# A change to a kernel

A Trainium2 kernel in raw Bass. Each change is traced through the code before it is run; then its result is given, and at the end why.

## The inputs

From the reference program:

~~~python
kernel_name = 'mk_adaln_d1_jaxref_r8_ed8d82'
~~~

The reference program's inputs, by name, type and shape:

~~~text
L0_attn_x: float32 [1, 1024, 256]
L0_attn_Wq: float32 [256, 256]
L0_attn_bq: float32 [256]
L0_attn_Wk: float32 [256, 256]
L0_attn_bk: float32 [256]
L0_attn_Wv: float32 [256, 256]
L0_attn_bv: float32 [256]
L0_attn_Wo: float32 [256, 256]
L0_attn_bo: float32 [256]
L0_attn_slopes: float32 [16]
L0_ffn_router_w: float32 [16, 256]
L0_ffn_expert_bias: float32 [16]
L0_ffn_gate_proj: float32 [16, 256, 224]
L0_ffn_up_proj: float32 [16, 256, 224]
L0_ffn_down_proj: float32 [16, 224, 256]
L0_c: float32 [1, 256]
L0_wmod: float32 [256, 1536]
~~~

## The kernel

This version passes the check below. Parts that the changes do not touch are left out, as marked.

~~~python
from contextlib import ExitStack
import numpy as np
import concourse.bass as bass
from concourse import mybir
F32 = mybir.dt.float32
BF16 = mybir.dt.bfloat16
U32 = mybir.dt.uint32
I32 = mybir.dt.int32
ALU = mybir.AluOpType
ACT = mybir.ActivationFunctionType
AX_X = mybir.AxisListType.X
P = 128
T = 1024
NT = T // P
E = 256
KE = E // P
H = 16
D = E // H
G = 4
QG = T // G
H_LOOP = 14
N_SUM = H_LOOP * NT
CH = 512
NCH = T // CH
TC = CH // P
NU = NCH * NT
LN_EPS = 1e-5
GATE_MIN = 0.25
HT = P // D
Q_PARTS = (0, 1, 0, 1, 2, 0)
K_PARTS = (0, 0, 1, 1, 0, 2)
R_MX = 4 * D
R_QK = 6 * D
# ... lines 34 to 38 left out
SLOTS = 2
# ... lines 40 to 42 left out
N_PROJ = {(-2, 1): 2, (-2, 2): 2, (-2, 3): 2, (-1, 0): 2}
NX = 16
TOPK = 4
INTER = 224
IH = INTER // 2
WARM_LOAD = 14
WARM_GATHER = 10
NTAB = 48
OWN_DVE = (0, 2, 4, 6)
# ... lines 52 to 57 stand in the diff
    i = np.arange(P)[:, None]
    dist = -np.abs(i - (np.arange(W_DIST)[None, :] - DIST0)).astype(np.float32)
    c = (np.arange(P) % NT)[:, None]
    j = np.arange(T)[None, :]
    same = (j // P) == c
    alibi_key = np.where(same, 0, -np.abs(j - P * c)).astype(np.float32)
    alibi_sign = np.sign(np.arange(NT)[None, :] - c).astype(np.float32)
    pick = np.zeros((P, G * (D + 1)), np.float32)
    for g in range(G):
        for d in range(D + 1):
            pick[32 * g + d, (D + 1) * g + d] = 1.0
    t = np.arange(T)
    rows = [((t // P) % TC == k) * 1.0 for k in range(TC)]
    qrows = np.stack(rows * 3 + [r * (t % P) for r in rows] * 3)
    return {
        "ident": np.eye(P, dtype=np.float32),
        "dist": dist,
        "alibi_key": alibi_key,
        "alibi_sign": alibi_sign,
# ... lines 77 to 85 stand in the diff
def on_partitions(ap, n):
    return bass.AP(ap.tensor, ap.offset, [[0, n]] + [list(a) for a in ap.ap])
def adaln_block(nc, a, out):
    with ExitStack() as ctx:
        def sb(name, shape, dt=F32):
            return ctx.enter_context(nc.sbuf_tensor(name, shape, dt))
        def sem(name):
            return ctx.enter_context(nc.semaphore(name))
        def dram(name, shape, dt):
            return nc.dram_tensor(name, shape, dt, kind="Internal").ap()
        q_rows = dram("q_rows", [H, 6 * D, T], BF16)
        k_rows = dram("k_rows", [H, 6 * D, T], BF16)
        al_rows = dram("al_rows", [6, H * NT, T], BF16)
        os_rows = dram("os_rows", [H_LOOP, 2 * D, T], F32)
        inv_rows = dram("inv_rows", [H_LOOP, T], F32)
        xn_rows = dram("xn_rows", [T, E], F32)
        z_rows = dram("z_rows", [TOPK * T, E], F32)
        w_gu = sb("w_gu", [P, NX, KE, 2 * INTER])
        w_dn = sb("w_dn", [P, NX, 2, E])
        flat_gu = w_gu[:].rearrange("p x k n -> p (x k n)")
        flat_dn = w_dn[:].rearrange("p x k n -> p (x k n)")
        def carver(flat):
            used = [0]
            def carve(shape, dt=F32):
                n = int(np.prod(shape[1:])) * (1 if dt in (F32, U32, I32) else 2) // (1 if dt in (F32, U32, I32) else 4)
# ... lines 111 to 131 left out
        rw_raw = early([NX, E])
        x_sb = sb("x_sb", [P, NT, E])
        hT = sb("hT", [P, KE, T])
        wo_sb = sb("wo_sb", [P, KE, E])
        cond = sb("cond", [P, KE])
        cond_silu = sb("cond_silu", [P, KE])
        cond_bc = sb("cond_bc", [P, KE, P])
        modc = sb("modc", [P, 4, KE])
        gates = sb("gates", [P, 2, E])
        qk_bias = sb("qk_bias", [P, 2, KE])
        q_bias_s = sb("q_bias_s", [P, KE])
# ... lines 143 to 154 stand in the diff
        mv = sb("mv", [P, NT, 2])
        std = sb("std", [P, NT])
        rstd = sb("rstd", [P, NT])
        al_sign = sb("al_sign", [P, NT])
        sign_part = sb("sign_part", [P, 3, NT], BF16)
        v_all = sb("v_all", [P, NT, E])
        q_st = sb("q_st", [P, SLOTS, T], BF16)
        k_st = sb("k_st", [P, NCH, SLOTS, T], BF16)
        qx = sb("qx", [P, 2, T], BF16)
        kx = sb("kx", [P, 2, CH], BF16)
        v_st = sb("v_st", [P, 2, NT, 32])
        bias_t = sb("bias_t", [P, 2, W_DIST])
# ... lines 167 to 171 left out
        probs = sb("probs", [P, 4, T])
        o_sb = sb("o_sb", [P, 2, QG])
        rsum = sb("rsum", [P, 2, G])
        attn_l = sb("attn_l", [P, 2, G, 2 * D])
        sum_c = sb("sum_c", [N_SUM, P])
        attT = sb("attT", [P, KE, T])
        inv = hT
        al_rest = attT[:, 0, :]
        xn = v_all
# ... lines 181 to 193 stand in the diff
        over = late([P, NX, NT])
        n_tiles = late([P, NX])
        ends = late([P, NX])
        starts = late([P, NX])
        pos = late([P, NT, TOPK])
# ... lines 199 to 209 stand in the diff
        exp_i = late([1, NTAB], I32)
        late = carver(probs[:].rearrange("p s n -> p (s n)"))
        xg = late([P, 4, E])
        xT = late([P, 2, KE, P])
        silu = late([P, 2, INTER])
        hid = late([P, 2, INTER])
        hidT = late([P, 2, 2, P])
# ... lines 217 to 224 stand in the diff
        z_sb += [v_all[:, TC * n:TC * n + TC, :].rearrange("p t e -> p (t e)") for n in range(2)]
        z_sb = [z.rearrange("p (j e) -> p j e", j=TOPK) for z in z_sb]
        ps = ctx.enter_context(nc.psum_tensor("ps", [P, 8, CH], F32))
        pick = route[:, 0:G * (D + 1)]
        ps_max = [ps[:, 2 * b:2 * b + 2, :] for b in range(2)]
        ps_st = [ps[:, 4 + b, :] for b in range(3)]
        ps_o = ps[:, 7, 0:QG]
        ps_m = ps[0:NT, 7, QG:QG + P]
        ps_ot = ps[:, 0, 0:2 * G * (D + 1)].rearrange("p (b g d) -> p b g d", b=2, g=G)
        ps_turn = [ps[P - 2 * D:P, 4 + n, :] for n in range(2)]
# ... lines 235 to 254 left out
        act_evac = sem("act_evac")
# ... lines 256 to 289 left out
        pv_done = sem("pv_done")
# ... lines 291 to 308 left out
        w_done = sem("w_done")
        y1_ready = sem("y1_ready")
        x2_done = sem("x2_done")
        var2_done = sem("var2_done")
        stats_done = sem("stats_done")
        std2_done = sem("std2_done")
        rstd2_done = sem("rstd2_done")
        xn_done = [sem("xn_done0"), sem("xn_done1")]
        xn_stored = sem("xn_stored")
# ... lines 318 to 329 stand in the diff
        tab_parts = sem("tab_parts")
        tab_done = sem("tab_done")
        gathered = [sem(f"gathered{s}") for s in range(4)]
        xgT_ready = sem("xgT_ready")
        xT_act = sem("xT_act")
        xT_dve = sem("xT_dve")
        gu_ready = sem("gu_ready")
        silu2_done = sem("silu2_done")
        hid_done = sem("hid_done")
        hidT_ready = sem("hidT_ready")
        hidT_evac = sem("hidT_evac")
        y_ready = sem("y_ready")
# ... lines 342 to 349 left out
        WQ, WK, MODA, XT, Q0, K0, WV, WO, MODB, GATE, V0, Q1, K1 = 0, 1, 2, 3, 7, 9, 11, 12, 13, 14, 15, 19, 21
        N_GROUPS = 23
        emptied_by = (["dve"] * 3 + ["act", "dve"] * 2 + ["act"] * 16)
        bank_of = [0, 1, 2, 3, 4, 5, 6, 7, 2, 3, 4, 5, 6, 2, 3, 4, 5, 6, 7, 4, 5, 6, 4]
        def count(group, engine):
            return sum(e == engine for e in emptied_by[:group + 1])
        def wait_emptied(eng, group):
            s = dve_evac if emptied_by[group] == "dve" else act_evac
# ... lines 358 to 362 left out
        def steps(step):
            for c in range(-2, H):
                step(c)
        def maxima(c, p):
            g, q = (c + 1, 6) if p == 0 else (c + 2, 2 * p - 2)
            return (g, q) if 0 <= g < H else None
        def own_unit(j):
            return NCH * j + j // TC
# ... lines 371 to 378 left out
        def store_term(eng, w, f, first, last, g):
            rows, part = ((q_rows, Q_PARTS[g]), (k_rows, K_PARTS[g]))[w]
            return eng.dma_start(rows[first:last, D * g:D * g + D, :],
                                 qk_part[D * first - P * f:D * last - P * f, w, f, part, :])
        @block.sync
        def _(sp):
# ... lines 385 to 388 left out
            sp.dma_start(ident[:], a["ident"]).then_inc(ident_in, 16)
# ... lines 390 to 400 left out
            sp.dma_start(q_st[R_QK:R_QK + R_AL], a["query_rows"].bitcast(BF16).unsqueeze(1).broadcast_to([R_AL, SLOTS, T])).then_inc(rows_in, 16)
            sp.dma_start(k_st[R_QK + R_AL:R_ALL].rearrange("p c s n -> p (c s) n"),
                         a["one_rows"].bitcast(BF16).unsqueeze(1).broadcast_to([R_M, NCH * SLOTS, T])).then_inc(rows_in, 16)
            def store_head(h, w):
                rows, p0 = (q_rows, k_rows)[w], D * h
                for k in range(2):
                    src = (qk_part[p0:p0 + D, 0, 0, 0:2, :] if w == 0 else
                           qk_part[p0:p0 + D, 1, 0, k:k + 1, :].broadcast_to([D, 2, T]))
                    sp.dma_start(rows[h, 2 * D * k:2 * D * k + 2 * D, :].rearrange("(g r) t -> r g t", g=2),
# ... lines 410 to 419 left out
            def load_st(h):
                s = h % SLOTS
                sp.dma_start(q_st[0:R_QK, s, :], q_rows[h]).then_inc(st_in[s], 16)
                for ch in range(NCH):
                    sp.dma_start(k_st[0:R_QK, ch, s, :], k_rows[h]).then_inc(st_in[s], 16)
            def load_al(h):
                s = h % SLOTS
                for ch in range(NCH):
                    sp.dma_start(k_st[R_QK:R_QK + R_AL, ch, s, :],
# ... lines 429 to 447 left out
            def store_o(h):
                sp.wait_ge(o_evac, h + 1)
                sp.dma_start(os_rows[h].rearrange("r (g n) -> g r n", g=G), o_sb[:, h % 2, :]).then_inc(o_stored[h % 2], 16)
            def place_rows(g):
                sp.wait_ge(m_done, g + 1)
                for r in range(R_M):
                    to = R_QK + R_AL + r
                    sp.dma_start(q_st[to:to + 1, g % SLOTS, :].rearrange("p (i x) -> p i x", i=NT),
                                 m_row[:, r, :]).then_inc(m_in, 16)
            def step(c):
                if c == H - 2:
                    store_o(c - 1)
                if 2 <= c + 1 < H:
# ... lines 461 to 469 left out
                if 0 <= c + 1 < H:
                    place_rows(c + 1)
                if 2 <= c + 3 < H:
                    if c == -1:
                        sp.wait_ge(qk_terms, 16 * 8)
                    if c + 3 == HT:
                        sp.wait_ge(qk_stored[2], 16 * 12)
                    sp.wait_ge(max_used, NT * c + 2 * NT)
                    load_max(c + 3)
                if c == -1:
# ... lines 480 to 485 stand in the diff
                             xn[:, TC * hf:TC * hf + TC, :]).then_inc(xn_stored, 16)
            for s in range(4):
                sp.wait_ge(scattered[s], 16 * len(range(s, MAX_TILES, 4)))
            for t in range(NT):
                sp.dma_start(z_sb[t], z_rows.rearrange("(j t p) e -> p t j e", p=P, j=TOPK)[:, t]).then_inc(z_in[t], 16)
            for t in range(NT):
                if t in SUM_DVE:
                    sp.wait_ge(acc_done, SUM_DVE.index(t) + 1)
# ... lines 494 to 498 left out
        def _(act):
# ... lines 500 to 513 left out
            for ch in range(NCH):
                g = XT + KE * ch
                act.wait_ge(pe_group, g + 1)
                act.activation(hT[:, 0, CH * ch:CH * ch + CH], ps[:, bank_of[g], :], ACT.Identity,
                               bias=modc[:, 0, 0:1], scale=modc[:, 1, 0:1]).then_inc(act_evac, 1)
            def evac_qk(n, g, w, f, ch):
# ... lines 520 to 523 left out
                act.activation(qk_f[:, n % 2], ps[:, bank_of[g], :], ACT.Identity, bias=bias,
                               scale=D ** -0.5 if w == 0 else 1.0).then_inc(act_evac, 1)
                act.wait_ge(act_evac, count(g, "act"))
                act.copy(qk_part[:, w, f, 0, CH * ch:CH * ch + CH], qk_f[:, n % 2]).then_inc(qk_first, 1)
            def second_part(n, w, f, ch):
                act.wait_ge(qk_rest, n + 1)
                act.copy(qk_part[:, w, f, 1, CH * ch:CH * ch + CH], qk_r[:, n % 2]).then_inc(qk_second, 1)
# ... lines 531 to 537 left out
            act.wait_ge(consts_in, 16 * 4)
            act.wait_ge(q_bias_done, 1)
            for n in range(4):
                evac_qk(n, Q0 + n, n // 2, 0, n % 2)
            for w in range(2, 4):
                act.wait_ge(pe_group, WV + w - 1)
                act.copy(wT[:, w].rearrange("p k f -> p (k f)"), ps[:, bank_of[WV + w - 2], :]).then_inc(act_evac, 1)
            act.wait_ge(dist_in, 16)
            act.wait_ge(slopes_in, 16)
# ... lines 547 to 553 stand in the diff
                act.wait_ge(pe_group, V0 + g + 1)
                act.copy(v_all[:, 2 * g:2 * g + 2, :].rearrange("p t e -> p (t e)"), ps[:, bank_of[V0 + g], :]).then_inc(act_evac, 1)
                act.wait_ge(qk_second, 4)
                for w in range(2):
                    store_term(act, w, 0, 2, HT, g).then_inc(qk_terms, 16)
            make_bias_t(1)
            call_table(ACT.Exp)
            for n in range(4, 8):
                evac_qk(n, Q1 + n - 4, (n - 4) // 2, 1, n % 2)
                if 4 < n < 7:
                    second_part(n - 1, (n - 5) // 2, 1, (n - 1) % 2)
            def part_rows(g):
# ... lines 566 to 568 left out
                act.copy(m_f[:], ps_m).then_inc(m_copied, 1)
# ... lines 570 to 572 left out
            def step(c):
                for u in range(NU):
                    j, ch = u // NCH, u % NCH
                    if c >= 0:
# ... lines 577 to 580 left out
                        if ch == 0 and 4 * c + (j - 4) // 2 + 1 > 0:
                            act.wait_ge(pv_done, 4 * c + (j - 4) // 2 + 1)
# ... lines 583 to 586 left out
                    if u == 3 and 1 <= c + 1 < H:
# ... lines 588 to 590 left out
            def evac_o(h):
                act.wait_ge(pv_done, 4 * h + 4)
                if h >= 2:
                    act.wait_ge(o_stored[h % 2], 16 * (h // 2))
                act.copy(o_sb[:, h % 2, :], ps_o).then_inc(o_evac, 1)
            steps(step)
            evac_o(H - 1)
            def root(hf):
                act.wait_ge(var2_done, hf + 1)
                act.activation(std[:, TC * hf:TC * hf + TC], std[:, TC * hf:TC * hf + TC], ACT.Sqrt).then_inc(std2_done, 1)
            call_table(ACT.Sqrt)
            act.wait_ge(turned, 1)
            act.copy(attT[P - 2 * D:P, 1, 0:CH], ps_turn[0]).then_inc(att_act, 1)
            root(0)
            act.wait_ge(rstd2_done, 1)
            for t in range(TC):
                act.activation(xn[:, t, :], x_sb[:, t, :], ACT.Identity, bias=shift2[:, t:t + 1],
                               scale=rstd[:, t:t + 1]).then_inc(xn_done[0], 1)
            root(1)
            for g in range(4):
                hf, k = g // KE, g % KE
# ... lines 612 to 617 stand in the diff
            call_table(ACT.Silu)
            def tile(i, c):
                k = 4 * i + c if isinstance(i, int) else None
                if k is None or k + 1 < MAX_TILES:
                    act.wait_ge(xgT_ready, at(i, c + 1) + 1)
                    if k is None or k + 1 >= 2:
                        act.wait_ge(gu_ready, at(i, c + 1) - 1)
                    act.activation(xT[:, (c + 1) % 2, 0, :], ps[:, 0, 0:P], ACT.Identity,
                                   bias=modc[:, 2, 0:1], scale=modc[:, 3, 0:1]).then_inc(xT_act, 1)
                if k is None or 0 <= k - 1 < MAX_TILES:
# ... lines 628 to 630 left out
                    act.copy(hidT[0:IH, (c - 1) % 2], ps[0:IH, 4 + (c - 1) % 2, 0:2 * P].rearrange("p (a n) -> p a n", a=2)).then_inc(hidT_evac, 1)
# ... lines 632 to 638 left out
            for t in SUM_POOL:
                act.wait_ge(z_in[t], 16)
                for j in range(TOPK):
# ... lines 642 to 644 left out
        def _(pool):
            pool.dma_start(al_sign[:], a["alibi_sign"]).then_inc(sign_in, 16)
            pool.dma_start(slope_hc[:], bass.AP(a["slopes"].tensor, a["slopes"].offset, [[1, H], [0, NT], [1, 1]])).then_inc(sign_in, 16)
            pool.dma_start(slopes[:], on_partitions(a["slopes"], P)).then_inc(slopes_in, 16)
            for n, b in enumerate(("bq", "bk")):
                pool.dma_start(qk_bias[:, n, :], a[b].rearrange("(k p) -> p k", p=P), allow_slow_non_contiguous=True).then_inc(consts_in, 16)
            pool.dma_start(v_bias[:], on_partitions(a["bv"], P)).then_inc(consts_in, 16)
            pool.dma_start(o_bias[:], on_partitions(a["bo"], P)).then_inc(consts_in, 16)
            pool.dma_start(x_bias[:], on_partitions(a["expert_bias"], P)).then_inc(late_in, 16)
            pool.dma_start(triangle[:].rearrange("p a b -> p (a b)"), a["triangle"].bitcast(BF16)).then_inc(late_in, 16)
            pool.dma_start(route[:], a["route"]).then_inc(late_in, 16)
            pool.memset(v_st[:], 0.0).then_inc(v_init, 1)
            pool.wait_ge(v_init, 1)
            pool.memset(v_st[:, :, :, D:2 * D], 1.0).then_inc(v_init, 1)
# ... lines 659 to 666 left out
            def stage_v(h):
                if h >= 2:
                    pool.wait_ge(pv_done, 4 * h - 4)
                pool.tensor_copy(v_st[:, h % 2, :, 0:D], v_all[:, :, D * h:D * h + D]).then_inc(v_staged, 1)
            chain = [0]
            def link(ins):
                chain[0] += 1
                ins.then_inc(pool_chain, 1)
                pool.wait_ge(pool_chain, chain[0])
# ... lines 676 to 698 left out
            for g in range(4):
                pool.wait_ge(act_evac, count(V0 + g, "act"))
                last = pool.tensor_tensor(v_all[:, 2 * g:2 * g + 2, :], v_all[:, 2 * g:2 * g + 2, :],
                                          v_bias[:].unsqueeze(1).broadcast_to([P, 2, E]), ALU.add)
# ... lines 703 to 720 left out
            pool.tensor_scalar(modc[:, 3, :], modc[:, 3, :], 1.0, None, ALU.add).then_inc(raw_mod, 1)
            def gate_signs():
                pool.wait_ge(act_evac, count(GATE, "act"))
                link(pool.tensor_scalar(gsign[:], gates[:], 0.0, 2.0, ALU.is_ge, ALU.mult))
                link(pool.tensor_scalar(gsign[:], gsign[:], -1.0, None, ALU.add))
# ... lines 726 to 728 left out
            def gate_output():
                link(pool.tensor_tensor(gates[:], gabs[:], gsign[:], ALU.mult))
                pool.wait_ge(act_evac, count(WO, "act"))
                pool.tensor_tensor(wo_sb[:], wT[:, 3], gates[:, 0:1, :].broadcast_to([P, KE, E]), ALU.mult).then_inc(wo_done, 1)
            def add_o_bias():
                link(pool.tensor_tensor(o_bias[:], o_bias[:], gates[:, 0, :], ALU.mult))
                pool.wait_ge(xh_done, NT)
                pool.tensor_tensor(x_sb[:], x_sb[:], o_bias[:].unsqueeze(1).broadcast_to([P, NT, E]), ALU.add).then_inc(xg_done, 1)
# ... lines 737 to 742 left out
            def join_heads():
                for s in range(2):
                    pool.wait_ge(o_stored[s], 16 * H_LOOP // 2)
                half = P // D
                pool.dma_start(sum_c[:], os_rows[:, D, :].rearrange("h (a n) -> h a n", n=P)).then_inc(sums_in, 16)
                pool.dma_start(attT[:, 0, :], os_rows[0:half, 0:D, :]).then_inc(att_in, 16)
                pool.dma_start(attT[0:D * (H_LOOP - half), 1, :], os_rows[half:H_LOOP, 0:D, :]).then_inc(att_in, 16)
# ... lines 750 to 752 left out
                for k, (first, last) in enumerate(((0, half), (half, H_LOOP))):
                    pool.dma_start(inv[0:(last - first) * D, k, :],
                                   inv_rows[first:last].unsqueeze(1).broadcast_to([last - first, D, T])).then_inc(att_in, 16)
            def step(c):
                if 1 <= c and c + 1 < H:
                    stage_v(c + 1)
                if 0 <= c and c + 3 < H:
                    make_bias_d(c + 3)
                if 1 <= c + 1 < H:
                    split_rows(c + 1)
                if 0 <= c and c + 3 < H:
                    make_bias_p(c + 3)
                if 0 <= c < 3:
                    pool.wait_ge(qk_split, 8)
                    for w in range(2):
                        for g in (2 * c, 2 * c + 1):
                            store_term(pool, w, 1, HT, H, g).then_inc(qk_stored[2], 16)
# ... lines 770 to 786 left out
                if c == H - 2:
# ... lines 788 to 790 left out
            def first_expert(c):
                return max(0, min(c, H - 3) - C_EXP) + max(0, c - H + 3) * 3
            steps(step)
            load_expert(H - 1)
# ... lines 795 to 802 left out
            def scatter(n):
                pool.wait_ge(y_evac, n + 1)
                pool.indirect_dma_start(z_rows, bass.IndirectOffsetOnAxis(ap=tab_i[:, n, 1:2].bitcast(U32), axis=0),
                                        y_sb[:, n % 4, :], None, bounds_check=TOPK * T - 1,
# ... lines 807 to 816 left out
            for n, t in enumerate(SUM_POOL):
                for j in range(TOPK):
                    pool.wait_ge(z_scaled, TOPK * n + j + 1)
                    ins = pool.tensor_tensor(x_sb[:, t, :], x_sb[:, t, :], z_sb[t][:, j, :], ALU.add)
                    if j < TOPK - 1:
# ... lines 822 to 824 left out
        def _(dve):
# ... lines 826 to 828 left out
            def link(ins):
                chain[0] += 1
                ins.then_inc(dve_chain, 1)
                dve.wait_ge(dve_chain, chain[0])
# ... lines 833 to 840 left out
            dve.tensor_scalar(std[:], mv[:, :, 1], LN_EPS, None, ALU.add).then_inc(var_done, 1)
# ... lines 842 to 846 left out
            for w in range(2):
                dve.wait_ge(pe_group, WQ + w + 1)
                dve.tensor_copy(wT[:, w].rearrange("p k f -> p (k f)"), ps[:, bank_of[WQ + w], :]).then_inc(dve_evac, 1)
# ... lines 850 to 855 left out
            dve.tensor_copy(al_part[:, 3:6, :].rearrange("p g (j n) -> p g j n", n=P),
                            sign_part[:].unsqueeze(3).broadcast_to([P, 3, NT, P])).then_inc(sign_done, 1)
            dve.wait_ge(pe_group, MODA + 1)
            dve.tensor_copy(modc[:, 0:2, :].rearrange("p m k -> p (m k)"), ps[:, bank_of[MODA], 0:2 * KE]).then_inc(dve_evac, 1)
            dve.wait_ge(dve_evac, MODA + 1)
            dve.tensor_scalar(modc[:, 1, :], modc[:, 1, :], 1.0, None, ALU.add).then_inc(mod_done, 1)
            dve.wait_ge(mod_done, 1)
            for ch in range(NCH):
                g = XT + KE * ch + 1
                dve.wait_ge(pe_group, g + 1)
                dve.tensor_scalar(hT[:, 1, CH * ch:CH * ch + CH], ps[:, bank_of[g], :], modc[:, 1, 1:2], modc[:, 0, 1:2],
                                  ALU.mult, ALU.add).then_inc(dve_evac, 1)
            dve.tensor_copy(cond_bc[:], cond_silu[:].unsqueeze(2).broadcast_to([P, KE, P])).then_inc(bc_done, 1)
            dve.wait_ge(consts_in, 16 * 4)
            dve.tensor_scalar(q_bias_s[:], qk_bias[:, 0, :], D ** -0.5, None, ALU.mult).then_inc(q_bias_done, 1)
# ... lines 871 to 879 left out
            def step(c):
                for p in range(NT // 2):
# ... lines 882 to 888 left out
                    if c == H - 2 and p == 3:
                        invert_sums()
                    if c == H - 1 and p == 2:
                        normalise_last(H - 2)
                    if c == H - 1 and p == 3:
                        dve.wait_ge(att_in, 16 * 4)
                        normalise(slice(0, P), 0)
                        normalise(slice(0, P - 2 * D), 1)
            def row_max(g, q):
# ... lines 898 to 905 left out
                dve.tensor_tensor_reduce(
                    junk[:, n % 2, :], ps_max[n % 2].rearrange("p b n -> p (b n)"), bias_t[:, g % 2, off:off + T], 1.0, -3.0e38,
                    ALU.add, ALU.max, mx[:, g % 2, q:q + 1]).then_inc(max_used, 1)
            def own_tile(c, j):
# ... lines 910 to 914 left out
                dve.tensor_tensor(bank[:, t * P:t * P + P], bank[:, t * P:t * P + P], bias_d[:, c % D_SLOTS, :],
                                  ALU.add).then_inc(own_done, 1)
# ... lines 917 to 919 left out
            def normalise_last(h):
                dve.wait_ge(ot_ready, h - H_LOOP + 1)
                link(dve.reciprocal(rsum[:], ps_ot[:, :, :, D]))
                n = D * (h - H_LOOP)
                dve.tensor_tensor(attn_l[:, :, :, n:n + D], ps_ot[:, :, :, 0:D],
                                  rsum[:].unsqueeze(3).broadcast_to([P, 2, G, D]), ALU.mult).then_inc(att_last, 1)
# ... lines 926 to 928 left out
            normalise_last(H - 1)
            dve.wait_ge(turned, 2)
            dve.tensor_copy(attT[P - 2 * D:P, 1, CH:T], ps_turn[1]).then_inc(att_dve, 1)
            dve.wait_ge(xg_done, 1)
            def residual(t):
                dve.wait_ge(y1_ready, t + 1)
                dve.tensor_tensor(x_sb[:, t, :], ps[:, y1_banks[t % 4], 0:E], x_sb[:, t, :], ALU.add).then_inc(x2_done, 1)
                dve.wait_ge(x2_done, t + 1)
                dve.bn_stats(stats[:, t, :], x_sb[:, t, :]).then_inc(stats_done, 1)
            def variance(hf):
                dve.wait_ge(stats_done, TC * hf + TC)
                for n in range(TC * hf, TC * hf + TC):
                    last = dve.bn_aggr(mv[:, n, :], stats[:, n, :])
                link(last)
                dve.tensor_scalar(std[:, TC * hf:TC * hf + TC], mv[:, TC * hf:TC * hf + TC, 1], LN_EPS, None,
                                  ALU.add).then_inc(var2_done, 1)
# ... lines 945 to 954 left out
            residual(7)
            variance(1)
            dve.wait_ge(std2_done, 2)
            link(dve.reciprocal(rstd[:, TC:NT], std[:, TC:NT]))
            for t in range(TC, NT):
                dve.tensor_scalar(xn[:, t, :], x_sb[:, t, :], mv[:, t, 0:1], rstd[:, t:t + 1],
                                  ALU.subtract, ALU.mult).then_inc(xn_done[1], 1)
            col = [G * (D + 1)]
# ... lines 963 to 974 stand in the diff
                link(last)
                for t in range(TC * hf, TC * hf + TC):
                    last = dve.max_index(top8_i[:, t, :], top8[:, t, :], logits[:, t, :])
                link(last)
                r = slice(TC * hf, TC * hf + TC)
# ... lines 980 to 987 stand in the diff
            link(dve.tensor_reduce(top_s, top_e, AX_X, ALU.add))
            link(dve.reciprocal(top_s, top_s))
            dve.tensor_tensor(top_w, top_e, top_s.unsqueeze(2).broadcast_to([P, NT, TOPK]), ALU.mult).then_inc(w_top_done, 1)
            dve.wait_ge(before_ready, 1)
            counts = ps[:, 3, 0:NX]
            link(dve.tensor_tensor(over, counts.unsqueeze(2).broadcast_to([P, NX, NT]),
                                   c_sizes.unsqueeze(1).broadcast_to([P, NX, NT]), ALU.is_gt))
            link(dve.tensor_reduce(n_tiles, over, AX_X, ALU.add))
            dve.memset(starts, 1.0)
            link(dve.tensor_copy(before, ps[:, 2, 0:P].rearrange("p (t x) -> p t x", t=NT)))
# ... lines 998 to 1027 stand in the diff
            dve.wait_ge(tab_parts, 1)
            link(dve.scalar_tensor_tensor(out=tab_f, in0=ps[:, 4, NTAB:2 * NTAB], scalar=float(P), in1=tab_f,
# ... lines 1030 to 1035 stand in the diff
                    dve.wait_ge(xgT_ready, at(i, c + 1) + 1)
                    if k is None or k + 1 >= 2:
                        dve.wait_ge(gu_ready, at(i, c + 1) - 1)
                    dve.tensor_scalar(xT[:, (c + 1) % 2, 1, :], ps[:, 1, 0:P], modc[:, 3, 1:2], modc[:, 2, 1:2],
                                      ALU.mult, ALU.add).then_inc(xT_dve, 1)
                if k is None or 0 <= k < MAX_TILES:
                    dve.wait_ge(silu2_done, at(i, c) + 1)
                    if k is None or k >= 2:
                        dve.wait_ge(hidT_ready, at(i, c) - 1)
# ... lines 1045 to 1053 left out
            for t in SUM_DVE:
                dve.wait_ge(z_in[t], 16)
                for j in range(TOPK):
                    ins = dve.scalar_tensor_tensor(out=x_sb[:, t, :], in0=z_sb[t][:, j, :], scalar=top_w[:, t, j:j + 1],
                                                   in1=x_sb[:, t, :], op0=ALU.mult, op1=ALU.add)
                    if j < TOPK - 1:
# ... lines 1060 to 1062 left out
        def _(pe):
            def group(g):
                b = bank_of[g]
                if b in bank_of[:g]:
                    wait_emptied(pe, max(n for n in range(g) if bank_of[n] == b))
                return ps[:, b, :]
            def transpose_w(w, g):
                pe.wait_ge(w_in[w], 16)
                b = group(g)
                for k in range(KE):
                    for f in range(KE):
                        last = pe.transpose(b[:, k * E + f * P:k * E + f * P + P],
                                            w_raw[:, w, f, k * P:k * P + P], ident[:])
# ... lines 1076 to 1083 left out
            def project_t(g, w, f, ch, k):
                b = group(g) if k == 0 else ps[:, bank_of[g], :]
                ins = pe.matmul(b, wT[:, w, k, f * P:f * P + P], hT[:, k, CH * ch:CH * ch + CH],
# ... lines 1087 to 1089 left out
            def later_group(n):
                if n == 0:
                    pe.wait_ge(wmod_in[1], 16)
                    b = group(MODB)
                    modulations(b, 3, 2)
                    pe.wait_ge(router_in, 16)
                    for k in range(KE):
                        last = pe.transpose(b[:, 32 + k * NX:32 + k * NX + NX], rw_raw[:, k * P:k * P + P], ident[0:NX, 0:NX])
# ... lines 1098 to 1106 left out
                else:
                    pe.wait_ge(act_evac, count(WV, "act"))
                    b = group(V0 + n - 2)
                    for half in range(2):
                        t = 2 * (n - 2) + half
                        for k in range(KE):
                            last = pe.matmul(b[:, half * E:half * E + E], hT[:, k, t * P:t * P + P], wT[:, 2, k, :],
# ... lines 1114 to 1119 left out
            keep_warm(WARM_LOAD, bank_of[Q0])
# ... lines 1121 to 1126 left out
            for n in range(4):
# ... lines 1128 to 1130 left out
                for t in range(TC):
                    last = pe.transpose(b[:, t * P:t * P + P], xh[:, TC * ch + t, k * P:k * P + P], ident[:])
                last.then_inc(pe_group, 1)
            for g0, w in ((Q0, 0), (K0, 1)):
                for ch in range(NCH):
                    pe.wait_ge(act_evac, count(XT + KE * ch, "act"))
# ... lines 1137 to 1144 left out
            def project_rest(count):
                for s in range(projected[0], projected[0] + count):
                    n, k = s // KE, s % KE
                    project_t(Q1 + n, n // NCH, 1, n % NCH, k)
                projected[0] += count
            def step(c):
                if c == 0:
                    pe.wait_ge(act_evac, count(N_GROUPS - 1, "act"))
                    pe.wait_ge(rows_in, 16 * 2)
                    pe.wait_ge(late_in, 16 * 3)
                for p in range(NT // 2):
# ... lines 1156 to 1159 left out
                    if p == 1 and 0 <= c + 1 < H:
# ... lines 1161 to 1173 left out
                    if c == H - 1 and p == 1:
                        merge_o(H - 2)
            def scores(g, q):
                n, s = NT * g + q, g % 2
                if n == 0:
                    pe.wait_ge(dve_evac, count(N_GROUPS - 1, "dve"))
                    pe.wait_ge(act_evac, count(GATE, "act"))
# ... lines 1181 to 1184 left out
                for r in range(2):
                    k = slice(R_MX * r, R_MX * r + R_MX)
                    last = pe.matmul(ps_max[n % 2][:, r, :], qx[k, s, q * P:q * P + P], kx[k, s, :], start=True, stop=True)
                last.then_inc(max_ready, 1)
            def scores_t(c, j, ch):
                s, u = c % SLOTS, NCH * j + ch
# ... lines 1191 to 1199 left out
                for g in range(G):
                    r = j * P + 32 * g
                    last = pe.matmul(ps_st[n % 3][32 * g:32 * g + 32, :], k_st[0:R_ALL, ch, s, r:r + 32],
                                     q_st[0:R_ALL, s, CH * ch:CH * ch + CH], start=True, stop=not own)
                if own:
                    t = j % TC
                    for g in range(G):
                        last = pe.matmul(ps_st[n % 3][32 * g:32 * g + 32, t * P:t * P + P], ident[:, 32 * g:32 * g + 32],
                                         bias_d[:, c % D_SLOTS, :], start=False, stop=True)
                last.then_inc(st_ready, 1)
            def sum_pv(c, pair):
                if pair == 0:
                    pe.wait_ge(v_staged, c + 1)
                    pe.wait_ge(m_copied, min(H, c + 2))
# ... lines 1214 to 1216 left out
                for j in (2 * pair, 2 * pair + 1):
                    for g in range(G):
                        last = pe.matmul(ps_o[32 * g:32 * g + 32], v_st[:, c % 2, j, :], probs[:, j % 4, QG * g:QG * g + QG],
                                         start=(j == 0), stop=(j == NT - 1))
                last.then_inc(pv_done, 1)
            def rows_t(g):
                pe.wait_ge(max_used, NT * g + NT)
                if g == 0:
                    pe.wait_ge(act_evac, count(V0 + 3, "act"))
                elif g >= 2:
                    pe.wait_ge(o_evac, g - 1)
                pe.transpose(ps_m, mx[:, g % 2, :], ident[:]).then_inc(mT_ready, 1)
            def merge_o(h):
                pe.wait_ge(o_evac, h + 1)
                if h == H - 1:
# ... lines 1232 to 1240 left out
            sum_pv(H - 1, 3)
# ... lines 1242 to 1245 left out
            merge_o(H - 1)
            pe.wait_ge(att_last, 2)
            for t in range(NT):
                g, b = t // 2, t % 2
                last = pe.matmul(ps_turn[t // TC][:, t % TC * P:t % TC * P + P], attn_l[:, b, g, :], ident[:],
                                 start=True, stop=True)
                if t % TC == TC - 1:
                    last.then_inc(turned, 1)
            pe.wait_ge(att_done, 2)
            for t in range(NT):
                if t == 0:
                    pe.wait_ge(att_act, 1)
                if t == TC:
                    pe.wait_ge(att_dve, 1)
                if t >= 4:
                    pe.wait_ge(x2_done, t - 3)
# ... lines 1262 to 1280 stand in the diff
                pe.matmul(ps[:, 2, n * NX:P], triangle[:, 1, :], flat_mask[:, 0:P - n * NX], start=(n == 1), stop=False,
                          skip_group_check=True)
            pe.matmul(ps[:, 2, 0:P], triangle[:, 0, :], flat_mask, start=False, stop=True, skip_group_check=True)
# ... lines 1284 to 1296 stand in the diff
            def expert(i, c):
                return pe.value_load(exp_i[0:1, bass.ds(at(i, c), 1)], min_val=0, max_val=NX - 1)
            def tile(i, c):
                k = 4 * i + c if isinstance(i, int) else None
                if k is None or 0 <= k < MAX_TILES:
                    e = expert(i, c)
                if k is None or k + 1 < MAX_TILES:
                    s = (c + 1) % 4
                    pe.wait_ge(gathered[s], (i + (c + 1) // 4) * 16 + 16)
                    if k is None or k + 1 >= 1:
                        pe.wait_ge(xT_act, at(i, c + 1))
                        pe.wait_ge(xT_dve, at(i, c + 1))
                    for kk in range(KE):
                        last = pe.transpose(ps[:, kk, 0:P], xg[:, s, kk * P:kk * P + P], ident[:])
                    last.then_inc(xgT_ready, 1)
                if k is None or 0 <= k - 1 < MAX_TILES:
# ... lines 1313 to 1315 left out
                    for kk in range(2):
                        last = pe.transpose(ps[0:IH, 4 + (c - 1) % 2, kk * P:kk * P + P],
                                            hid[:, (c - 1) % 2, kk * IH:kk * IH + IH], ident[:])
# ... lines 1319 to 1345 left out
def kernel(**inputs):
# ... lines 1347 to 1349 left out
    arrays = {short: np.ascontiguousarray(inputs[name]) for short, name in _INPUTS.items()}
    arrays["x"] = arrays["x"].reshape(T, E)
# ... lines 1352 to 1357 left out
    return r.results[0]["out_0"].reshape(1, T, E)
~~~

## The check

Each version is built for the chip and then run in the instruction-level simulator with its race detector on. The run must end, and the outputs must be finite and agree with the reference within bounds. A version can fail by a data race, a semaphore race, a deadlock, NaN or inf, wrong values, a read of memory that it has not written, or a refusal by the build. The simulator fills memory that was never written with NaN and refuses most reads of bytes that still belong to an earlier tile. The race detector takes semaphore waits and drains, with what follows from them, as order. Queue order serves between TensorE's matmuls and transposes, except in the row-tile case below; on another engine it does not order a compute instruction's write after an earlier compute instruction's read, whatever the distance. It also counts as data races, when nothing orders them, two engines on one PSUM bank and 32-partition quadrant, reads included; two matmuls from different row tiles of one tiling mode into one bank and quadrant; and two Pool instructions in which different Q7 cores both read or both write the same 16 partitions, the cores being counted from each operand's start partition. A wait on an engine's compute instruction covers its earlier compute instructions. Most reads of SBUF or PSUM bytes last written under another tensor's name are refused, padding included.

## Change 1, to the kernel above

~~~diff
--- before.py
+++ after.py
@@ -52,6 +52,7 @@
 SUM_DVE = (0, 1, 3, 4, 6, 7)
 SUM_POOL = (2, 5)
 MAX_TILES = (T * TOPK + NX * (P - 1)) // P
+CODES = (NT * np.arange(TOPK)[None, :] + np.arange(NT)[:, None]).reshape(-1)
 def host_constants():
     def bf16_bits(a):
         return (np.ascontiguousarray(a, np.float32).view(np.uint32) >> 16).astype(np.uint16)
@@ -77,9 +78,10 @@
         "query_rows": bf16_bits(qrows),
         "one_rows": bf16_bits(-np.ones((R_M, T))),
         "triangle": bf16_bits(np.concatenate([np.triu(np.ones((P, P)), 1), np.ones((P, P))], 1)),
+        "lo_rep": bf16_bits(np.repeat(np.arange(P), NT * TOPK)),
+        "hi_rep": bf16_bits(np.concatenate([np.repeat(np.arange(NTAB), NT * TOPK), CODES])),
         "route": np.concatenate([pick] + [np.broadcast_to(r, (P, r.shape[-1])) for r in (
-            np.arange(NX), P * np.arange(NT), np.arange(NTAB), np.arange(P),
-            np.arange(1, P + 1)[:, None], (NT * np.arange(TOPK)[None, :] + np.arange(NT)[:, None]).reshape(-1))
+            np.arange(NX), P * np.arange(NT), np.arange(1, P + 1)[:, None])
             for r in [np.asarray(r).reshape(-1 if np.ndim(r) == 1 else P, *([] if np.ndim(r) == 1 else [-1]))]],
             1).astype(np.float32),
     }
@@ -143,12 +145,12 @@
         v_bias = sb("v_bias", [P, E])
         o_bias = sb("o_bias", [P, E])
         x_bias = sb("x_bias", [P, NX])
-        rwT = sb("rwT", [P, KE, NX])
+        rwT = sb("rwT", [P, KE, 2, NX])
         slopes = sb("slopes", [P, H])
         slope_hc = sb("slope_hc", [P, 1])
         ident = sb("ident", [P, P])
         triangle = sb("triangle", [P, 2, P], BF16)
-        route = sb("route", [P, G * (D + 1) + NX + NT + NTAB + P + 1 + NT * TOPK])
+        route = sb("route", [P, G * (D + 1) + NX + NT + 1])
         dist = sb("dist", [P, W_DIST])
         table_call = sb("table_call", [1, 8])
         stats = sb("stats", [P, NT, 6])
@@ -181,13 +183,15 @@
         late = carver(bias_t[:].rearrange("p s n -> p (s n)"))
         shift2 = late([P, TC])
         logits = late([P, NT, NX])
+        scores_x = late([P, NCH, P])
         top8 = late([P, NT, 8])
         top8_i = late([P, NT, 8], U32)
         top_i = late([P, NT, TOPK])
         top_w = late([P, NT, TOPK])
         top_e = late([P, NT, TOPK])
         top_s = late([P, NT])
-        hot = late([P, NT, TOPK, NX])
+        hot = late([P, NT, TOPK, NX], BF16)
+        pairs = late([P, NT, 2, NX], BF16)
         hot_a = late([P, NT, TOPK, NX])
         mask = late([P, NT, NX], BF16)
         before = late([P, NT, NX])
@@ -199,11 +203,10 @@
         pos_i = late([P, NT, TOPK], I32)
         lo_i = late([P, NT, TOPK], I32)
         hi_i = late([P, NT, TOPK], I32)
-        lo_f = late([P, NT, TOPK])
-        hi_f = late([P, NT, TOPK])
+        lo_b = late([P, NT, TOPK], BF16)
+        hi_b = late([P, NT, TOPK], BF16)
         tab_f = late([P, NTAB])
         tab_e = late([P, NTAB])
-        slots_b = late([P, P], BF16)
         tab_i = late([P, NTAB, 2], I32)
         ended = late([NTAB, NX])
         exp_f = late([NTAB, 1])
@@ -217,8 +220,10 @@
         y_sb = late([P, 4, E])
         tab_n = NT * TOPK
         late = carver(probs[:].rearrange("p s n -> p (s n)"))
-        hot_lo = late([P, tab_n, P], BF16)
-        hot_hi = late([P, 2, tab_n, NTAB], BF16)
+        hot_lo = late([P, P, tab_n], BF16)
+        hot_hi = late([P, 2, NTAB, tab_n], BF16)
+        lo_rep = k_st[:].rearrange("p c s n -> p (c s n)")
+        hi_rep = q_st[:].rearrange("p s n -> p (s n)")[:, 0:(NTAB + 1) * tab_n]
         z_sb = [k_st[:, s].rearrange("p s n -> p (s n)").bitcast(F32) for s in range(NCH)]
         z_sb += [v.rearrange("p s n -> p (s n)").bitcast(F32) for v in (q_st[:], qx[:])]
         z_sb += [hT[:, k, :] for k in range(KE)]
@@ -318,12 +323,15 @@
         xnT_ready = sem("xnT_ready")
         xnT_evac = sem("xnT_evac")
         logits_ready = sem("logits_ready")
+        lt_ready = sem("lt_ready")
+        lt_evac = [sem(f"lt_evac{n}") for n in range(NCH)]
         top_shift = sem("top_shift")
         top_exp = sem("top_exp")
         w_top_done = sem("w_top_done")
         mask_done = sem("mask_done")
         before_ready = sem("before_ready")
         hot_done = sem("hot_done")
+        rep_in = sem("rep_in")
         table_ready = sem("table_ready")
         exp_col = sem("exp_col")
         exp_row = sem("exp_row")
@@ -480,6 +488,9 @@
                     sp.wait_ge(qk_split, 4)
                     store_terms(1, 2, HT, (4, 5))
             steps(step)
+            sp.wait_ge(pv_done, 4 * H)
+            sp.dma_start(lo_rep, on_partitions(a["lo_rep"].bitcast(BF16), P)).then_inc(rep_in, 16)
+            sp.dma_start(hi_rep, on_partitions(a["hi_rep"].bitcast(BF16), P)).then_inc(rep_in, 16)
             for hf in range(NCH):
                 sp.wait_ge(xn_done[hf], TC)
                 sp.dma_start(xn_rows.rearrange("(t p) e -> p t e", p=P)[:, TC * hf:TC * hf + TC, :],
@@ -547,7 +558,7 @@
             make_bias_t(0)
             act.wait_ge(pe_group, MODB + 1)
             act.copy(modc[:, 2:4, :].rearrange("p m k -> p (m k)"), ps[:, bank_of[MODB], 0:2 * KE]).then_inc(raw_mod, 1)
-            act.copy(rwT[:].rearrange("p k n -> p (k n)"), ps[:, bank_of[MODB], 32:32 + KE * NX]).then_inc(act_evac, 1)
+            act.copy(rwT[:], ps[:, bank_of[MODB], 32:32 + KE * NX].rearrange("p (k x) -> p k x", k=KE).unsqueeze(2).broadcast_to([P, KE, 2, NX])).then_inc(act_evac, 1)
             act.wait_ge(pe_group, GATE + 1)
             act.copy(gates[:].rearrange("p g e -> p (g e)"), ps[:, bank_of[GATE], :]).then_inc(act_evac, 1)
             for g in range(4):
@@ -612,6 +623,8 @@
                 act.wait_ge(xnT_ready, g + 1)
                 act.activation(hT[:, k, CH * hf:CH * hf + CH], ps[:, 4 + g, :], ACT.Identity,
                                bias=modc[:, 2, k:k + 1], scale=modc[:, 3, k:k + 1]).then_inc(xnT_evac, 1)
+            act.wait_ge(lt_ready, 2)
+            act.copy(scores_x[:, 1, :], ps[:, 1, 0:P]).then_inc(lt_evac[1], 1)
             call_table(ACT.Exp)
             act.wait_ge(top_shift, 1)
             act.activation(top_e, top_w, ACT.Exp).then_inc(top_exp, 1)
@@ -963,12 +976,14 @@
             def consts(n):
                 col[0] += n
                 return route[:, col[0] - n:col[0]]
-            c_experts, c_sizes, c_tiles, c_slots, c_token, c_code = (consts(n) for n in (NX, NT, NTAB, P, 1, NT * TOPK))
+            c_experts, c_sizes, c_token = (consts(n) for n in (NX, NT, 1))
+            dve.wait_ge(lt_ready, 1)
+            dve.tensor_copy(scores_x[:, 0, :], ps[:, 0, 0:P]).then_inc(lt_evac[0], 1)
             dve.wait_ge(late_in, 16 * 3)
             for hf in range(NCH):
                 dve.wait_ge(logits_ready, hf + 1)
                 link(dve.tensor_tensor(logits[:, TC * hf:TC * hf + TC, :],
-                                       ps[:, hf, 0:TC * NX].rearrange("p (t x) -> p t x", t=TC),
+                                       ps[:, hf, P:2 * P].rearrange("p (t x) -> p t x", t=TC)[:, :, 0:NX],
                                        x_bias[:].unsqueeze(1).broadcast_to([P, TC, NX]), ALU.add))
                 for t in range(TC * hf, TC * hf + TC):
                     last = dve.max(top8[:, t, :], logits[:, t, :])
@@ -980,8 +995,8 @@
                 link(dve.tensor_copy(top_i[:, r], top8_i[:, r, 0:TOPK]))
                 link(dve.tensor_tensor(hot[:, r], top_i[:, r].unsqueeze(3).broadcast_to([P, TC, TOPK, NX]),
                                        c_experts.unsqueeze(1).unsqueeze(1).broadcast_to([P, TC, TOPK, NX]), ALU.is_equal))
-                link(dve.tensor_reduce(before[:, r], hot[:, r].rearrange("p t j x -> p t x j"), AX_X, ALU.add))
-                dve.tensor_copy(mask[:, r], before[:, r]).then_inc(mask_done, 1)
+                link(dve.tensor_tensor(pairs[:, r], hot[:, r, 0:2], hot[:, r, 2:4], ALU.add))
+                dve.tensor_tensor(mask[:, r], pairs[:, r, 0], pairs[:, r, 1], ALU.add).then_inc(mask_done, 1)
             dve.tensor_tensor(top_w, top8[:, :, 0:TOPK], top8[:, :, 0:1].broadcast_to([P, NT, TOPK]),
                               ALU.subtract).then_inc(top_shift, 1)
             dve.wait_ge(top_exp, 1)
@@ -998,30 +1013,35 @@
             link(dve.tensor_tensor_scan(ends, starts, n_tiles, 0.0, ALU.mult, ALU.add))
             link(dve.tensor_tensor(starts, ends, n_tiles, ALU.subtract))
             link(dve.tensor_scalar(starts, starts, float(P), None, ALU.mult))
-            link(dve.tensor_scalar(ended, ends[0:NTAB], c_token[0:NTAB], None, ALU.is_lt))
-            link(dve.tensor_reduce(exp_f, ended, AX_X, ALU.add))
-            dve.tensor_scalar(exp_f, exp_f, float(NX - 1), None, ALU.min).then_inc(exp_col, 1)
             link(dve.tensor_tensor(before, before, starts.unsqueeze(1).broadcast_to([P, NT, NX]), ALU.add))
             link(dve.tensor_tensor(hot_a, hot, before.unsqueeze(2).broadcast_to([P, NT, TOPK, NX]), ALU.mult))
             link(dve.tensor_reduce(pos, hot_a, AX_X, ALU.add))
             link(dve.tensor_copy(pos_i, pos))
             dve.tensor_scalar(hi_i, pos_i, 7, None, ALU.logical_shift_right)
             link(dve.tensor_scalar(lo_i, pos_i, P - 1, None, ALU.bitwise_and))
-            dve.tensor_copy(hi_f, hi_i)
-            link(dve.tensor_copy(lo_f, lo_i))
-            link(dve.tensor_copy(slots_b, c_slots))
-            dve.tensor_tensor(hot_hi[:, 0], hi_f.rearrange("p t j -> p (t j)").unsqueeze(2).broadcast_to([P, tab_n, NTAB]),
-                              c_tiles.unsqueeze(1).broadcast_to([P, tab_n, NTAB]), ALU.is_equal).then_inc(hot_done, 1)
+            dve.tensor_copy(hi_b, hi_i)
+            link(dve.tensor_copy(lo_b, lo_i))
+            dve.wait_ge(rep_in, 32)
+            part = tab_n // 4
+            def low(n):
+                r = slice(part * n, part * n + part)
+                dve.tensor_tensor(hot_lo[:, :, r], lo_b.rearrange("p t j -> p (t j)")[:, r].unsqueeze(1).broadcast_to([P, P, part]),
+                                  lo_rep.rearrange("p (s n) -> p s n", n=tab_n)[:, :, r], ALU.is_equal).then_inc(hot_done, 1)
+            rep = hi_rep.rearrange("p (s n) -> p s n", n=tab_n)
+            dve.tensor_tensor(hot_hi[:, 0], hi_b.rearrange("p t j -> p (t j)").unsqueeze(1).broadcast_to([P, NTAB, tab_n]),
+                              rep[:, 0:NTAB], ALU.is_equal).then_inc(hot_done, 1)
+            low(0)
             dve.wait_ge(hot_done, 1)
-            dve.tensor_tensor(hot_hi[:, 1], hot_hi[:, 0], c_code.unsqueeze(2).broadcast_to([P, tab_n, NTAB]),
+            dve.tensor_tensor(hot_hi[:, 1], hot_hi[:, 0], rep[:, NTAB:NTAB + 1].broadcast_to([P, NTAB, tab_n]),
                               ALU.mult).then_inc(hot_done, 1)
-            dve.wait_ge(hot_done, 2)
+            low(1)
+            dve.wait_ge(hot_done, 3)
             dve.tensor_scalar(hot_hi[:, 0], hot_hi[:, 0], c_token, None, ALU.mult).then_inc(hot_done, 1)
-            for n in range(tab_n):
-                dve.tensor_scalar(hot_lo[:, n, :], slots_b, lo_f[:, n // TOPK, n % TOPK:n % TOPK + 1], None,
-                                  ALU.is_equal).then_inc(hot_done, 1)
-            dve.wait_ge(exp_row, 1)
-            dve.tensor_copy(exp_i, ps[0:1, 5, 0:NTAB])
+            low(2)
+            low(3)
+            link(dve.tensor_scalar(ended, ends[0:NTAB], c_token[0:NTAB], None, ALU.is_lt))
+            link(dve.tensor_reduce(exp_f, ended, AX_X, ALU.add))
+            dve.tensor_scalar(exp_f, exp_f, float(NX - 1), None, ALU.min).then_inc(exp_col, 1)
             dve.wait_ge(table_ready, 1)
             dve.tensor_copy(tab_f, ps[:, 4, 0:NTAB])
             dve.tensor_scalar(tab_e, ps[:, 4, 0:NTAB], 0.0, 2.0 * TOPK * T, ALU.is_equal, ALU.mult).then_inc(tab_parts, 1)
@@ -1030,6 +1050,8 @@
                                           op0=ALU.mult, op1=ALU.add))
             link(dve.scalar_tensor_tensor(out=tab_i[:, :, 1], in0=tab_f, scalar=-1.0, in1=tab_e, op0=ALU.add, op1=ALU.add))
             dve.tensor_scalar(tab_i[:, :, 0], tab_i[:, :, 1], T - 1, None, ALU.bitwise_and).then_inc(tab_done, 1)
+            dve.wait_ge(exp_row, 1)
+            dve.tensor_copy(exp_i, ps[0:1, 5, 0:NTAB])
             def tile(i, c):
                 k = 4 * i + c if isinstance(i, int) else None
                 if k is None or k + 1 < MAX_TILES:
@@ -1262,19 +1284,31 @@
                 if t >= 3:
                     project_o(t, 0)
                 project_o(t, 1).then_inc(y1_ready, 1)
-            for hf in range(NCH):
-                pe.wait_ge(xn_done[hf], TC)
+            def turn_xn(hf, k):
+                for t in range(TC):
+                    last = pe.transpose(ps[:, 4 + KE * hf + k, t * P:t * P + P], xn[:, TC * hf + t, k * P:k * P + P], ident[:])
+                last.then_inc(xnT_ready, 1)
+            def route_t(hf):
+                pe.wait_ge(xnT_evac, KE * hf + KE)
                 for k in range(KE):
                     for t in range(TC):
-                        last = pe.transpose(ps[:, 4 + KE * hf + k, t * P:t * P + P], xn[:, TC * hf + t, k * P:k * P + P], ident[:])
-                    last.then_inc(xnT_ready, 1)
-            for hf in range(NCH):
-                pe.wait_ge(xnT_evac, KE * hf + KE)
-                for t in range(TC):
-                    for k in range(KE):
-                        last = pe.matmul(ps[:, hf, t * NX:t * NX + NX], hT[:, k, (TC * hf + t) * P:(TC * hf + t) * P + P],
-                                         rwT[:, k, :], start=(k == 0), stop=(k == KE - 1))
-                last.then_inc(logits_ready, 1)
+                        last = pe.matmul(ps[32 * t:32 * t + 2 * NX, hf, 0:P], rwT[:, k].rearrange("p a x -> p (a x)"),
+                                         hT[:, k, (TC * hf + t) * P:(TC * hf + t) * P + P],
+                                         start=(k == 0), stop=(k == KE - 1))
+                last.then_inc(lt_ready, 1)
+            def turn_route(hf):
+                pe.wait_ge(lt_evac[hf], 1)
+                pe.transpose(ps[:, hf, P:2 * P], scores_x[:, hf, :], ident[:]).then_inc(logits_ready, 1)
+            pe.wait_ge(xn_done[0], TC)
+            for k in range(KE):
+                turn_xn(0, k)
+            route_t(0)
+            pe.wait_ge(xn_done[1], TC)
+            turn_xn(1, 0)
+            turn_route(0)
+            turn_xn(1, 1)
+            route_t(1)
+            turn_route(1)
             pe.wait_ge(mask_done, NCH)
             flat_mask = mask.rearrange("p t x -> p (t x)")
             for n in range(1, NT):
@@ -1284,13 +1318,14 @@
             for n in range(NT):
                 last = pe.matmul(ps[:, 3, 0:NX], triangle[:, 1, :], mask[:, n, :], start=(n == 0), stop=(n == NT - 1))
             last.then_inc(before_ready, 1)
+            for n in range(tab_n):
+                if n % (tab_n // 4) == 0:
+                    pe.wait_ge(hot_done, (5, 5, 6, 7)[n // (tab_n // 4)])
+                last = pe.matmul(ps[:, 4, 0:2 * NTAB], hot_lo[:, :, n], hot_hi[:, :, :, n], start=(n == 0),
+                                 stop=(n == tab_n - 1))
+            last.then_inc(table_ready, 1)
             pe.wait_ge(exp_col, 1)
             pe.transpose(ps[0:1, 5, 0:NTAB], exp_f, ident[0:NTAB, 0:NTAB]).then_inc(exp_row, 1)
-            for n in range(tab_n):
-                pe.wait_ge(hot_done, 4 + n)
-                last = pe.matmul(ps[:, 4, 0:2 * NTAB], hot_lo[:, n, :], hot_hi[:, :, n, :], start=(n == 0),
-                                 stop=(n == tab_n - 1))
-            last.then_inc(table_ready, 1)
             keep_warm(WARM_GATHER, 6)
             pe.wait_ge(tab_done, 1)
             pe.wait_ge(w_done, 16 * 3 * NX)
~~~

### Trace

1. The hunks in order.
 - `CODES`, new constants `lo_rep` (4096 values) and `hi_rep` (49*32 = 1568), and `route` cut to pick, experts, sizes, token.
 - `rwT` becomes [P, KE, 2, NX]. `route` shrinks.
 - Late buffers: `scores_x` and `pairs` are new, `hot` becomes BF16, `lo_b`/`hi_b` replace `lo_f`/`hi_f`, and `slots_b` goes.
 - `hot_lo` and `hot_hi` get `tab_n` innermost. `lo_rep` views `k_st` and `hi_rep` views `q_st`.
 - Semaphores `lt_ready`, `lt_evac[2]`, `rep_in` are new.
 - SP gains two DMAs behind `pv_done`.
 - ACT duplicates the router columns, and copies bank 1 to `scores_x`.
 - DVE copies bank 0, reads transposed logits, builds masks by adds, builds the table operands in four parts, moves the `ended`/`exp_f` lines, and moves the `exp_i` copy to after `tab_done`.
 - PE computes logits transposed, interleaves the halves, and moves the table matmuls ahead of the `exp_f` transpose.

2. Shapes and space. `k_st` holds 2*2*1024 = 4096 BF16 per partition, and `lo_rep` needs 128*32 = 4096. `q_st` holds 2048 against 1568. `hot_lo` is 8192 B and `hot_hi` 6144 B in a `probs` of 16384 B. The late carve changes by +1024 (`scores_x`) -1024 (`hot`) +512 (`pairs`) -128 -256 = +128 B, a small growth. Values up to 128 are exact in BF16. All fit.

3. Can the two DMAs overwrite staging data still in use? `sp.wait_ge(pv_done, 4 * H)` asks for 64. `sum_pv` increments once for each of 4 pairs over 16 heads, so 64 is the last one. The readers of `q_st` and `k_st` are the `scores_t` matmuls, earlier on PE, and that wait covers them. DVE waits `rep_in` for 32, the total of two DMAs, so a partial count cannot satisfy it. The bytes stay under the names `k_st` and `q_st`. The later `z_in` loads into the same bytes come after `scattered`, hence after the table. Closed.

4. Router matmuls. For t = 0..3 the output is `ps[32 * t:32 * t + 2 * NX, hf, 0:P]`, 32 partitions, one quadrant each. The start flag at k = 0 clears only that quadrant's bits, per the Trainium skill's PSUM page, so the interleaving of t inside k is sound. Quadrant t holds the 16 experts twice, so all 128 rows are written. The transpose gives token p, column 32t + x; the reader takes `"p (t x)"` with t=4 and columns 0:16. This matches.

5. Does PE write bank 0 while something reads it? `route_t(0)` waits `xnT_evac` >= 2, which ACT raises after `root(1)`, which waits `var2_done` 2, after every `residual`. So all residual reads are past. `turn_route(0)` waits `lt_evac[0]`, raised by the DVE copy of bank 0. Between them PE writes only bank 6. Bank 1 follows the same path through ACT and `lt_evac[1]`. No conflict.

6. Could the interleaving deadlock? PE's `turn_xn(1, 0)` needs `xn_done[1]`, which DVE raises before waiting `lt_ready`. ACT's `root(1)` needs only DVE work fed by finished projections. ACT waits `lt_ready` 2 after its fourth `xnT_evac`, and PE reaches `route_t(1)` on `xnT_evac` 4. It runs through.

7. `hot_done` by hand on DVE: equality into `hot_hi[:, 0]` gives 1, `low(0)` 2, code product 3, `low(1)` 4, in-place token product 5, `low(2)` 6, `low(3)` 7. The code product waits 1, and the in-place product waits 3, so its source was read first. PE waits 5 at n = 0 and n = 8, 6 at n = 16, 7 at n = 24. Each quarter is written before its matmuls, and `hot_hi` is complete at 5. Closed.

8. Mask: `pairs` adds slots 0,1 to 2,3, then the two halves are added; all are 0/1 sums behind a `link`. `before` lost its first write, but its first reader now follows the copy from bank 2. Sound.

9. The expert row. `exp_col` rises after `low(3)`; PE waits it after the table matmuls, transposes into bank 5 and raises `exp_row`. DVE does not need `exp_row` before `table_ready`, so there is no cycle.

10. Is the moved `exp_i` copy still ordered before its reader? The old order was copy of `exp_i`, then `table_ready`, the table arithmetic with its links, then `tab_done`. PE waits `tab_done`, so a wait on a later DVE instruction covered the copy. The new order is `dve.tensor_scalar(tab_i[:, :, 0], ...).then_inc(tab_done, 1)`, then `dve.wait_ge(exp_row, 1)` and `dve.tensor_copy(exp_i, ps[0:1, 5, 0:NTAB])`. The copy now stands after the increment and carries no `then_inc` of its own.

11. The reader: `expert` does `pe.value_load(exp_i[0:1, ...])`. PE before it: `pe.wait_ge(tab_done, 1)` and `pe.wait_ge(w_done, 16 * 3 * NX)`. The first no longer covers the copy; the second counts weight loads. Could the first trip add an order? The trip driver is left out; by the guards the first step is k = -1. It loads no expert, waits `gathered[0]` (a DMA behind `tab_done`), skips the `xT_act`/`xT_dve` waits because k + 1 = 0, transposes, and raises `xgT_ready`. The step k = 0 begins with `e = expert(i, c)`, before its waits on `xT_dve`. The first DVE signal issued after the copy is `xT_dve`, which PE waits only after that load.

12. So no printed wait orders the DVE write of `exp_i` before PE's first load. `exp_row` runs from PE to DVE, the wrong way. The Trainium skill's overview page states that engines synchronise only through semaphores. On the clock the gather's length would probably let the small copy land first, giving right values, but a detector that goes by waits and drains sees a write and a read unordered.

13. Weighing: layouts, counts, banks and semaphore waits on the new router and table paths close. The single open place is `exp_i`: written after `tab_done`, without an increment, read by PE on `tab_done`. The pair is unordered on every schedule. The forecast is a data race on `exp_i` between the Vector copy and the TensorE register load.

Verdict before the run: it fails with a data race (chance of passing: 10 in 100).

### Result

The version failed with a data race.

~~~text
RaceCondition: Single-core race (core 0)
READ(bias_t) without proper synchronization with prior op WRITE(bias_t) which is DVE instruction #473, but this READ is only synchronized with DVE instructions through #472.
Prior Instruction I-2804 : DVE TensorCopy wait:S[exp_row]>=1 out=[dt.int32@bias_t_set+2253:[[3840, 1], [1, 48]]] in=[dt.float32@ps_set+2560:[[4096, 1], [1, 48]]] 
Current Instruction I-5973 :  PE TensorLoad out=[R[PE_tmp_load_bias_t_5972]] in=[dt.int32@bias_t_set+2253:[[3840, 1], [1, 1]]] 
~~~

## Trying a fix

Step 11 found it: the READ is instruction I-5973, the PE load in `expert`; the WRITE is I-2804, DVE #473, the `exp_i` copy, one past the #472 that PE's waits cover. PE needs a completion signal from that copy.

~~~diff
--- before.py
+++ after.py
@@ -1052,5 +1052,5 @@
             dve.tensor_scalar(tab_i[:, :, 0], tab_i[:, :, 1], T - 1, None, ALU.bitwise_and).then_inc(tab_done, 1)
             dve.wait_ge(exp_row, 1)
-            dve.tensor_copy(exp_i, ps[0:1, 5, 0:NTAB])
+            dve.tensor_copy(exp_i, ps[0:1, 5, 0:NTAB]).then_inc(exp_row, 1)
             def tile(i, c):
                 k = 4 * i + c if isinstance(i, int) else None
@@ -1329,4 +1329,5 @@
             keep_warm(WARM_GATHER, 6)
             pe.wait_ge(tab_done, 1)
+            pe.wait_ge(exp_row, 2)
             pe.wait_ge(w_done, 16 * 3 * NX)
             def expert(i, c):
~~~

`exp_row` reaches 1 from the PE transpose and 2 from the copy, which first waits for 1, so the second increment follows the DVE wait. PE's wait for 2 orders `exp_i` before every load, and the read of bank 5 before the expert tiles write there. PE raises 1 before waiting, so no cycle forms. `tab_done` stays early. No space is added. A fault in the expert loop or wrong values could still have been hidden, but the printed layouts agree. Chance of passing: 90 in 100.

The patched version passed the check.

The run confirms that the two added parts, tested together, clear the race; the patched version was not run on a chip. It cures the fault: PE now waits for the completion of the `exp_i` write itself. The first trip's transposes, which load no expert by the trace's reading, now also wait for the copy. Raising `tab_done` on the copy would order the load too, but everything else that waits on `tab_done` would then wait for the copy. By the trace's reading that includes the gathers, whose wait is in left-out lines; this form was not run.

## Why change 1 failed

The deciding rule is the check's: a wait on an engine's compute instruction covers that instruction and the engine's earlier compute instructions, not later ones. Before the change the copy stood ahead of the `tab_done` increment on the Vector queue, so PE's wait on that semaphore covered it.

The Trainium skill's overview calls unsynchronized access to the same memory by two engines a real hazard, so a chip is exposed too: a load that came first could get a wrong index.

The trace in hindsight. Steps 10 and 11 decided it, and the fault they name is the one reported. Recounted: `pv_done` 64, the late carve +128 B, `hot_done` 1 to 7 with PE waits 5, 5, 6, 7 all agree.

Step 11 guessed the trip driver, which is left out; the message confirms the missing order. Step 12's "would probably let the small copy land first" is a timing guess, not run. The patched version keeps the transposed router, the four-part table and the staging reuse, so the closings of steps 3 to 9 stand under this check.

To carry over. When an instruction is moved past an increment on its engine, look for every access on another engine that relied on that increment to come after the instruction, and check that some wait still orders the two at the new place.
